# A change to a kernel

A Trainium2 kernel in Tile. Each change is traced through the code before it is run; then its result is given, and at the end why.

## The inputs

From the reference program:

~~~python
kernel_name = 'mk_xattn_ffn_d2_seqx_r4_9ff374'
~~~

The reference program's inputs, by name, type and shape:

~~~text
x: float32 [2, 512, 1024]
ctx_4096: float32 [2, 1024, 1024]
mask_BxSxS2_ff0: float32 [2, 512, 1024]
L0_xattn_x1_scale: float32 [1]
L0_xattn_x1_zp: float32 [1]
L0_xattn_x2_scale: float32 [1]
L0_xattn_x2_zp: float32 [1]
L0_ffn_W: float32 [1024, 1024]
L0_ffn_b: float32 [1024]
L0_ffn_A: float32 [8, 16, 1024]
L0_ffn_B: float32 [8, 1024, 16]
L0_ffn_router_W: float32 [8, 1024]
L0_ffn_router_b: float32 [8]
L1_xattn_wq: float32 [1024, 4096]
L1_xattn_wk: float32 [1024, 1024]
L1_xattn_wv: float32 [1024, 1024]
L1_xattn_wo: float32 [4096, 1024]
L1_ffn_W_up: float32 [1024, 1024]
L1_ffn_gate_w: float32 [4, 1024]
L1_ffn_expert_bias: float32 [4]
L1_ffn_lora_A: float32 [4, 8, 1024]
L1_ffn_lora_B: float32 [4, 1024, 8]
~~~

## The kernel

This version passes the check below.

~~~python
from contextlib import ExitStack
from itertools import chain
import numpy as np
import concourse.bass as bass
import concourse.tile as tile
from concourse import mybir
from concourse._compat import with_exitstack
from concourse.bass import ts
from concourse.masks import make_identity
F32 = mybir.dt.float32
BF16 = mybir.dt.bfloat16
AF = mybir.ActivationFunctionType
ALU = mybir.AluOpType
AX = mybir.AxisListType
P = 128
B, S, D = 2, 512, 1024
S2 = 1024
NH, NKV, DH = 32, 8, 128
GRP = NH // NKV
E0, R0 = 8, 16
E1, R1 = 4, 8
Q_START, Q_END = 179, S - 1
LORA_SCALING = 2.0
EPS = 1e-5
QMAX = 255.0
RND = 12582912.0
QMID = 128.0
NT = S // P
NC = D // P
NKT = S2 // P
HALF = 512
ATT_SCALE = float(np.float32(1.0) / np.sqrt(np.float32(DH)))
@with_exitstack
def decoder_kernel(
    ctx: ExitStack,
    tc: tile.TileContext,
    x_in: bass.AP,
    ctx_in: bass.AP,
    ctxT_in: bass.AP,
    maskT_in: bass.AP,
    qparams: dict,
    w0T: bass.AP,
    b0: bass.AP,
    a0T: bass.AP,
    bl0T: bass.AP,
    r0T: bass.AP,
    rb0: bass.AP,
    wq: bass.AP,
    wk: bass.AP,
    wv: bass.AP,
    wo: bass.AP,
    wupT: bass.AP,
    gaT: bass.AP,
    ebias: bass.AP,
    bl1T: bass.AP,
    cos_in: bass.AP,
    sin_in: bass.AP,
    out: bass.AP,
):
    nc = tc.nc
    const = ctx.enter_context(tc.tile_pool(name="const", bufs=1))
    sb = ctx.enter_context(tc.tile_pool(name="sb", bufs=1))
    ps = ctx.enter_context(tc.tile_pool(name="ps", bufs=2, space=bass.MemoryType.PSUM))
    dr = ctx.enter_context(tc.tile_pool(name="dr", bufs=1, space=bass.MemoryType.DRAM))
    n_tiles = [0]
    def new(shape, tag, bufs, dtype=F32):
        n_tiles[0] += 1
        return sb.tile(list(shape), dtype, tag=tag, name=f"{tag}_{n_tiles[0]}", bufs=bufs)
    def u8(shape, dtype=F32):
        return new(shape, "u8", 14, dtype)
    def u4(shape, dtype=F32):
        return new(shape, "u4", 17, dtype)
    def u2(shape, dtype=F32):
        return new(shape, "u2", 10, dtype)
    def small(shape):
        return new(shape, "small", 16)
    def ps_wide():
        n_tiles[0] += 1
        return ps.tile([P, D], F32, tag="wide", name=f"wide_{n_tiles[0]}", bufs=2)
    def ps_b(shape=(P, HALF), dtype=F32):
        n_tiles[0] += 1
        return ps.tile(list(shape), dtype, tag="b", name=f"b_{n_tiles[0]}", bufs=4)
    def ps_tr():
        return ps_b((P, 4, P))
    def spill(shape, name):
        return dr.tile(list(shape), F32, tag=name, name=name, bufs=1)
    ident = const.tile([P, P], F32, name="ident")
    make_identity(nc, ident)
    eps_t = const.tile([P, 1], F32, name="eps_t")
    nc.gpsimd.memset(eps_t, EPS)
    prefer = const.tile([P, E1], F32, name="prefer")
    for e in range(E1):
        nc.gpsimd.memset(prefer[:, e : e + 1], float(E1 - e))
    sel = const.tile([P, E0], F32, name="sel")
    nc.vector.tensor_reduce(sel, ident.rearrange("p (e r) -> p e r", r=R0), AX.X, ALU.add)
    qp = {}
    for name, ap in qparams.items():
        t = const.tile([P, 1], F32, name=f"qp_{name}")
        nc.gpsimd.dma_start(t, ap.partition_broadcast(P))
        qp[name] = t
    for side in ("x1", "x2"):
        t = const.tile([P, 1], F32, name=f"qp_inv_{side}")
        nc.vector.reciprocal(t, qp[f"{side}_scale"])
        qp[f"{side}_inv"] = t
    c_x1 = const.tile([P, 1], F32, name="c_x1")
    c_x2 = const.tile([P, 1], F32, name="c_x2")
    for c_t, side in ((c_x1, "x1"), (c_x2, "x2")):
        nc.vector.tensor_scalar(c_t, qp[f"{side}_zp"], -1.0, QMID, ALU.mult, ALU.add)
    kc2 = const.tile([P, 1], F32, name="kc2")
    nc.vector.tensor_scalar_mul(kc2, c_x2, float(D))
    s12 = const.tile([P, 1], F32, name="s12")
    nc.vector.tensor_tensor(s12, qp["x1_scale"], qp["x2_scale"], ALU.mult)
    ident_b = const.tile([P, P], BF16, name="ident_b")
    nc.vector.tensor_copy(ident_b, ident)
    ones_b = const.tile([P, P], BF16, name="ones_b")
    nc.vector.memset(ones_b, 1.0)
    rb_t = const.tile([P, E0], F32, name="rb_t")
    nc.gpsimd.dma_start(rb_t, rb0.partition_broadcast(P))
    eb_t = const.tile([P, E1], F32, name="eb_t")
    nc.gpsimd.dma_start(eb_t, ebias.partition_broadcast(P))
    r0_t = const.tile([P, NC, E0], F32, name="r0_t")
    nc.gpsimd.dma_start(r0_t, r0T.rearrange("(c p) e -> p c e", p=P))
    NGA = E1 + E1 * R1
    ga_t = const.tile([P, NC, NGA], F32, name="ga_t")
    nc.gpsimd.dma_start(ga_t, gaT.rearrange("(c p) e -> p c e", p=P))
    cos_t = [const.tile([P, HALF], F32, name="cos_t"), None]
    sin_t = [const.tile([P, HALF], F32, name="sin_t"), None]
    evac = [0]
    def copy_out(dst, src):
        evac[0] += 1
        if evac[0] % 2:
            nc.scalar.copy(dst, src)
        else:
            nc.vector.tensor_copy(dst, src)
    def moments(x_t, mv):
        stats = small([P, 2, 6])
        for i in range(2):
            nc.vector.bn_stats(stats[:, i, :], x_t[:, ts(i, HALF)])
        nc.vector.bn_aggr(mv, stats)
    def scaled(x_t, mean, rstd):
        h = u4([P, D])
        nc.vector.tensor_scalar(h, x_t, mean, rstd, ALU.subtract, ALU.mult)
        return h
    def layernorm(x_t):
        mv = small([P, 2])
        moments(x_t, mv)
        rstd = small([P, 1])
        nc.scalar.activation(rstd, mv[:, 1:2], AF.Sqrt, bias=eps_t)
        nc.vector.reciprocal(rstd, rstd)
        return scaled(x_t, mv[:, 0:1], rstd)
    def all_moments(b):
        mv, ready = small([P, NT, 2]), []
        for t in range(NT):
            moments(rows(b, t), mv[:, t, :])
            yield ready
        rstd = small([P, NT])
        nc.scalar.activation(rstd, mv[:, :, 1], AF.Sqrt, bias=eps_t)
        yield ready
        nc.vector.reciprocal(rstd, rstd)
        ready += [(mv[:, t, 0:1], rstd[:, t : t + 1]) for t in range(NT)]
        yield ready
    def quantized(dst, src, side):
        nc.vector.tensor_scalar(
            src, src, qp[f"{side}_inv"], qp[f"{side}_zp"], ALU.mult, ALU.add
        )
        nc.vector.tensor_scalar(src, src, 0.0, QMAX, ALU.max, ALU.min)
        nc.vector.tensor_scalar(dst, src, RND, RND + QMID, ALU.add, ALU.subtract)
    def transposed(src, dsts):
        tr = ps_wide().rearrange("p (i n) -> p i n", n=P)
        for i in range(NC):
            nc.tensor.transpose(tr[:, i, :], src[:, ts(i, P)], ident)
        nc.scalar.copy(dsts[0], tr[:, 0:4, :])
        nc.vector.tensor_copy(dsts[1], tr[:, 4:8, :])
    def rope(dst, acc, half, scale):
        for _ in rope_steps(dst, acc, half, scale, nc.vector):
            pass
    def rope_steps(dst, acc, half, scale, eng):
        rot = u2([P, HALF])
        nc.scalar.activation(rot[0:64, :], acc[64:128, :], AF.Copy, scale=scale)
        nc.scalar.activation(rot[64:128, :], acc[0:64, :], AF.Copy, scale=scale)
        yield
        nc.vector.scalar_tensor_tensor(
            dst, acc, scale, cos_t[half], ALU.mult, ALU.mult
        )
        eng.tensor_tensor(rot, rot, sin_t[half], ALU.mult)
        eng.tensor_tensor(dst, dst, rot, ALU.add)
    def left_sums(eng, *args):
        return last_of(left_steps(eng, *args))
    def right_sums(eng, *args):
        return last_of(right_steps(eng, *args))
    def last_of(steps):
        for result in steps:
            pass
        return result
    def left_steps(eng, a11, a12, a21, a22, fresh):
        s1 = fresh()
        eng.tensor_tensor(s1, a21, a22, ALU.add)
        yield
        s2 = fresh()
        eng.tensor_tensor(s2, s1, a11, ALU.subtract)
        yield
        eng.tensor_tensor(a21, a11, a21, ALU.subtract)
        yield
        s4 = fresh()
        eng.tensor_tensor(s4, a12, s2, ALU.subtract)
        yield [a11, a12, s4, a22, s1, s2, a21]
    def right_steps(eng, b11, b12, b21, b22, fresh):
        t1 = fresh()
        eng.tensor_tensor(t1, b12, b11, ALU.subtract)
        yield
        t2 = fresh()
        eng.tensor_tensor(t2, b22, t1, ALU.subtract)
        yield
        eng.tensor_tensor(b12, b22, b12, ALU.subtract)
        yield
        t4 = fresh()
        eng.tensor_tensor(t4, b21, t2, ALU.subtract)
        yield [b11, b21, b22, t4, t1, t2, b12]
    def seven(product, emit):
        banks = {}
        for i in (1, 2, 6, 7, 5, 4, 3):
            first = {2: 1, 4: 7, 3: 5}.get(i, i)
            if i == first:
                banks[i] = ps_b()
            acc = banks[first]
            product(i, acc, i == first)
            if i == 1:
                u, c22, c21 = u2([P, HALF]), None, None
                nc.scalar.copy(u, acc)
            elif i == 2:
                emit(0, 0, acc)
            elif i == 6:
                nc.vector.tensor_tensor(u, u, acc, ALU.add)
            elif i == 7:
                c22 = u2([P, HALF])
                nc.vector.tensor_tensor(c22, u, acc, ALU.add)
            elif i == 5:
                nc.vector.tensor_tensor(c22, c22, acc, ALU.add)
                emit(1, 1, c22)
            elif i == 4:
                c21 = u2([P, HALF])
                nc.vector.tensor_tensor(c21, u, acc, ALU.add)
                emit(1, 0, c21)
            else:
                nc.vector.tensor_tensor(u, u, acc, ALU.add)
                emit(0, 1, u)
            yield
    def seven_onto(product, place, order=(1, 6, 2, 7, 5, 4, 3), u_first=False):
        banks = {}
        places = {2: (0, 0), 7: (1, 1), 5: (1, 1), 4: (1, 0), 3: (0, 1)}
        def add(c, what):
            nc.gpsimd.tensor_tensor(c, c, what, ALU.add)
        for i in order:
            first = {2: 1, 4: 7, 3: 5}.get(i, i)
            if i == first:
                banks[i] = ps_b()
            acc = banks[first]
            product(i, acc, i == first)
            if i == 1:
                u = u2([P, HALF])
                nc.scalar.copy(u, acc)
            elif i == 6:
                nc.vector.tensor_tensor(u, u, acc, ALU.add)
                if u_first:
                    for k in (5, 4, 3):
                        add(place(*places[k]), u)
            else:
                c = place(*places[i])
                nc.vector.tensor_tensor(c, c, acc, ALU.add)
                if i != 2 and i != 7 and not u_first:
                    add(c, u)
            yield
    def pair(a, b):
        for _ in range(2):
            next(a)
            yield
            next(b)
            yield
        yield from a
        yield from b
    def weave(main, side, every, skip=0):
        for i, _ in enumerate(main):
            if i >= skip and (i - skip) % every == 0:
                next(side, None)
    def advance(stretches, n):
        for _ in range(n):
            next(stretches)
    def accumulate(acc, pairs, start):
        for k, (lhsT, rhs) in enumerate(pairs):
            nc.tensor.matmul(
                acc,
                lhsT,
                rhs,
                start=start and k == 0,
                stop=k == len(pairs) - 1,
                skip_group_check=True,
            )
    def quad_weights(dram, q):
        raw = []
        for mh in range(2):
            for ch in range(2):
                w = u4([P, 4, 256])
                nc.sync.dma_start(w, dram[q, mh, ch])
                raw.append(w)
        return quad_sums(raw)
    def quad_sums(raw):
        return left_sums(nc.vector, *raw, lambda: u4([P, 4, 256]))
    x = [None] * B
    def rows(b, t):
        return x[b][t // 2][:, t % 2, :]
    def halves():
        return [u8([P, 2, D]) for _ in range(2)]
    kT_d = [[spill([P, S2], f"kT{b}_{g}") for g in range(NKV)] for b in range(B)]
    v_d = [[spill([P, NKT, 256], f"v{b}_{g}") for g in range(NKV // 2)] for b in range(B)]
    x_d = [[spill([P, 2, D], f"x{b}_{i}") for i in range(2)] for b in range(B)]
    q_d = [[spill([P, S], f"q{b}_{hd}") for hd in range(NH)] for b in range(B)]
    wo_d = [{i: spill([P, 2, HALF], f"wo{g}_{i}") for i in (4, 5, 6, 7)} for g in range(NKV)]
    def context_quarter(b, ch, kh, queue):
        t = u8([P, 4, HALF])
        queue.dma_start(
            t,
            ctxT_in[b, ts(ch, 4 * P), ts(kh, HALF)].rearrange("(c p) n -> p c n", p=P),
        )
        return t
    def context_sums(quarters):
        return right_sums(nc.vector, *quarters, lambda: u8([P, 4, HALF]))
    def quantized_product(b):
        x[b] = halves()
        for t in range(NT):
            nc.sync.dma_start(rows(b, t), x_in[b, ts(t, P), :])
        q2 = [u8([P, 4, D], BF16) for _ in range(2)]
        for k in range(NKT):
            c_t = u4([P, D])
            nc.sync.dma_start(c_t, ctx_in[b, ts(k, P), :])
            quantized(q2[k // 4][:, k % 4, :], c_t, "x2")
            if k % 2:
                yield
        x1T = u8([P, NC, S], BF16)
        rsum, l1s = [], []
        def turned(t):
            tr = ps_wide().bitcast(BF16)[:, 0 : NC * P].rearrange("p (c n) -> p c n", c=NC)
            for c in range(NC):
                nc.tensor.transpose(tr[:, c, :], l1s[t][:, ts(c, P)], ident_b)
            copy_out(x1T[:, :, ts(t, P)], tr)
        for t in range(NT):
            h = layernorm(rows(b, t))
            l1 = u2([P, D], BF16)
            quantized(l1, h, "x1")
            r = small([P, 1])
            nc.scalar.activation(h, l1, AF.Copy, accum_out=r)
            nc.vector.tensor_scalar(r, r, c_x2, None, ALU.mult)
            rsum.append(r)
            l1s.append(l1)
            if t > 1:
                turned(t - 2)
            yield
        turned(NT - 2)
        yield
        turned(NT - 1)
        cs = ps_wide()
        for n in range(2):
            for k in range(NKT):
                nc.tensor.matmul(
                    cs[:, ts(n, HALF)],
                    ones_b,
                    q2[k // 4][:, k % 4, ts(n, HALF)],
                    start=(k == 0),
                    stop=(k == NKT - 1),
                )
        csum = u4([P, D])
        nc.vector.tensor_scalar(csum, cs, kc2, c_x1, ALU.add, ALU.mult)
        yield
        for t in range(NT):
            acc = ps_wide()
            for n in range(2):
                for c in range(NC):
                    nc.tensor.matmul(
                        acc[:, ts(n, HALF)],
                        x1T[:, c, ts(t, P)],
                        q2[c // 4][:, c % 4, ts(n, HALF)],
                        start=(c == 0),
                        stop=(c == NC - 1),
                    )
            y = u4([P, D])
            nc.vector.scalar_tensor_tensor(y, acc, rsum[t], csum, ALU.add, ALU.add)
            xs = rows(b, t)
            nc.vector.scalar_tensor_tensor(xs, y, s12, xs, ALU.mult, ALU.add)
            yield
    def keys(b, q, ctx_ops, w):
        def group(m):
            def product(i, acc, start):
                accumulate(
                    acc,
                    [(w[i - 1][:, c, ts(m, P)], ctx_ops[i - 1][:, c, :]) for c in range(4)],
                    start,
                )
            def emit(i, j, src):
                dst = u2([P, HALF]) if (i, j) == (0, 0) else src
                rope(dst, src, j, 1.0)
                nc.sync.dma_start(kT_d[b][4 * q + 2 * i + m][:, ts(j, HALF)], dst)
            return seven(product, emit)
        return group(0), group(1)
    def values(b, q, ctx_ops, w):
        def blocks(kp):
            def product(i, acc, start):
                for n in range(2):
                    accumulate(
                        acc[:, ts(n, 256)],
                        [
                            (ctx_ops[i - 1][:, c, ts(2 * kp + n, P)], w[i - 1][:, c, :])
                            for c in range(4)
                        ],
                        start and n == 0,
                    )
            def emit(i, j, src):
                if (i, j) == (0, 0):
                    dst = u2([P, HALF])
                    nc.scalar.copy(dst, src)
                    src = dst
                nc.sync.dma_start(
                    v_d[b][2 * q + i][:, 4 * j + 2 * kp : 4 * j + 2 * kp + 2, :],
                    src.rearrange("p (k n) -> p k n", k=2),
                )
            return seven(product, emit)
        return blocks(0), blocks(1)
    def transposed_norm(b, places, ready=None):
        h = None
        for t in range(NT + 1):
            ahead = None
            if t < NT:
                ahead = scaled(rows(b, t), *ready[t]) if ready else layernorm(rows(b, t))
            if t:
                transposed(h, [places[j][t - 1] for j in range(2)])
            h = ahead
            yield
    def normed(b, tile, n, ready=None):
        if n == 2:
            hs = [tile([P, 4, S]) for _ in range(2)]
            quarters = [[hs[ch][:, :, ts(th, 256)] for ch in range(2)] for th in range(2)]
        else:
            quarters = [[tile([P, 4, 256]) for _ in range(2)] for _ in range(2)]
        steps = transposed_norm(
            b,
            [[quarters[t // 2][j][:, :, ts(t % 2, P)] for t in range(NT)] for j in range(2)],
            ready,
        )
        return quarters, steps
    def token_sums(quarters, fresh):
        return left_sums(
            nc.vector, quarters[0][0], quarters[0][1], quarters[1][0], quarters[1][1], fresh
        )
    def chunk(quarters, c, t):
        return quarters[t // 2][c // 4][:, c % 4, ts(t % 2, P)]
    def matrix(dram, tile, n):
        parts = []
        for i in range(4 // n):
            quarters = []
            for ch in range(2):
                for nh in range(2):
                    t = tile([P, n, HALF])
                    nc.sync.dma_start(
                        t,
                        dram[4 * P * ch + n * P * i : 4 * P * ch + n * P * (i + 1), ts(nh, HALF)].rearrange(
                            "(c p) n -> p c n", p=P
                        ),
                    )
                    quarters.append(t)
            parts.append(right_sums(nc.vector, *quarters, lambda: tile([P, n, HALF])))
        return lambda i, c: parts[c // n][i - 1][:, c % n, :]
    def linear(b, h_ops, w_ops, tT, bl):
        def blocks(s):
            lora = {2: (0, 0), 4: (1, 0), 5: (1, 1), 3: (2, 1)}
            def product(i, acc, start):
                pairs = [
                    (h_ops[i - 1][:, c, ts(s, P)], w_ops(i, c))
                    for c in range(4)
                ]
                if i in lora:
                    th, nh = lora[i]
                    pairs.append((tT()[th][:, ts(s, P)], bl[:, ts(nh, HALF)]))
                accumulate(acc, pairs, start)
            return seven_onto(
                product,
                lambda i, j: rows(b, 2 * i + s)[:, ts(j, HALF)],
                (1, 2, 6, 7, 5, 4, 3),
                True,
            )
        return pair(blocks(0), blocks(1))
    def split_tokens(tT, diff):
        nc.vector.tensor_tensor(diff, tT[:, 0:256], tT[:, 256:S], ALU.subtract)
        return tT[:, 0:256], tT[:, 256:S], diff
    def routed(b, quarters, a_t, b_t, result):
        for t in range(NT):
            nc.gpsimd.tensor_tensor(rows(b, t), rows(b, t), b_t, ALU.add)
        qm = small([P, 2, NC])
        for j in range(2):
            cs = slice(4 * j, 4 * j + 4)
            nc.vector.tensor_reduce(
                qm[:, 0, cs], quarters[0][j][:, :, Q_START:], AX.X, ALU.add
            )
            nc.vector.tensor_reduce(
                qm[:, 1, cs], quarters[1][j][:, :, : Q_END - 256], AX.X, ALU.add
            )
        nc.vector.tensor_tensor(qm[:, 0, :], qm[:, 0, :], qm[:, 1, :], ALU.add)
        nc.vector.tensor_scalar_mul(qm[:, 0, :], qm[:, 0, :], 1.0 / (Q_END - Q_START))
        yield
        yield
        racc = ps_b()
        for c in range(NC):
            nc.tensor.matmul(
                racc[:, :E0],
                qm[:, 0, c : c + 1].to_broadcast([P, P]),
                r0_t[:, c, :],
                start=(c == 0),
                stop=(c == NC - 1),
            )
        lg = small([P, E0])
        nc.vector.tensor_tensor(lg, racc[:, :E0], rb_t, ALU.add)
        nmx = small([P, 1])
        nc.vector.tensor_reduce(nmx, lg, AX.X, ALU.max, negate=True)
        ssum = small([P, 1])
        nc.scalar.activation(lg, lg, AF.Exp, bias=nmx, accum_out=ssum)
        nc.vector.reciprocal(ssum, ssum)
        nc.vector.tensor_tensor(lg, lg, sel, ALU.mult)
        rt = small([P, 1])
        nc.vector.tensor_reduce(rt, lg, AX.X, ALU.add)
        nc.vector.tensor_scalar(rt, rt, ssum, LORA_SCALING, ALU.mult, ALU.mult)
        yield
        yield
        yield
        tacc = ps_b()
        for th in range(2):
            for c in range(NC):
                nc.tensor.matmul(
                    tacc[:, ts(th, 256)],
                    a_t[:, c, :],
                    quarters[th][c // 4][:, c % 4, :],
                    start=(c == 0),
                    stop=(c == NC - 1),
                )
        tT, diff = u2([P, S]), u2([P, 256])
        nc.vector.tensor_scalar(tT, tacc, rt, None, ALU.mult)
        result[b] = split_tokens(tT, diff)
        yield
    def queries(q, h_ops, w, later=None):
        def head(m):
            def product(i, acc, start):
                accumulate(
                    acc,
                    [(w[i - 1][:, c, ts(m, P)], h_ops[i - 1][:, c, :]) for c in range(4)],
                    start,
                )
            def finish(i, j, src):
                dst = u2([P, HALF]) if (i, j) == (0, 0) else src
                eng = nc.vector if later is None else nc.gpsimd
                yield from rope_steps(dst, src, 0, ATT_SCALE, eng)
                nc.sync.dma_start(q_d[j][4 * q + 2 * i + m], dst)
            def emit(i, j, src):
                steps = finish(i, j, src)
                next(steps)
                if later is None:
                    next(steps, None)
                else:
                    later.append(steps)
            return seven(product, emit)
        return head(0), head(1)
    def output_sums(g):
        raw = []
        for kh in range(2):
            t = u8([P, 2, 2, HALF])
            nc.sync.dma_start(
                t,
                wo[ts(2 * g + kh, 2 * P), :].rearrange("(i p) (j n) -> p j i n", p=P, j=2),
            )
            raw.append(t)
        sums = u8([P, 2, 2, HALF])
        places = iter([sums[:, 0], sums[:, 1], raw[1][:, 0]])
        ops = right_sums(
            nc.vector, raw[0][:, 0], raw[0][:, 1], raw[1][:, 0], raw[1][:, 1], lambda: next(places)
        )
        for i in (4, 5, 6, 7):
            nc.sync.dma_start(wo_d[g][i], ops[i - 1])
    def output_operand(g, i):
        t = u4([P, 2, HALF])
        if i < 4:
            kh, nh = {1: (0, 0), 2: (1, 0), 3: (1, 1)}[i]
            nc.sync.dma_start(
                t,
                wo[ts(2 * g + kh, 2 * P), ts(nh, HALF)].rearrange("(i p) n -> p i n", p=P),
            )
        else:
            nc.sync.dma_start(t, wo_d[g][i])
        return t
    def over_partitions(src, op, negate=False):
        src = src.rearrange("p (q t) -> p t q", t=NT)
        tr = ps_wide()[:, 0:HALF].rearrange("p (t q) -> p t q", t=NT)
        for t in range(NT):
            nc.tensor.transpose(tr[:, t, :], src[:, t, :], ident)
        r = small([P, NT])
        nc.vector.tensor_reduce(r, tr, AX.X, op, negate=negate)
        return r
    def to_row(col):
        n_tiles[0] += 1
        row = dr.tile([S], F32, tag="row", name=f"row_{n_tiles[0]}", bufs=8)
        nc.scalar.dma_start(row.rearrange("(p t) -> p t", t=NT), col)
        return row
    def from_row(row):
        t = u2([P, S])
        nc.scalar.dma_start(t, row.partition_broadcast(P))
        return t
    mask = [None] * 4
    class Head:
        def __init__(self, n, kv, oT):
            self.b, self.hd = n // NH, n % NH
            self.kT, self.v = kv
            self.oT = oT
            self.qT = u2([P, S])
            nc.sync.dma_start(self.qT, q_d[self.b][self.hd])
            self.e = []
        def scores(self, j):
            if j % 2 == 0:
                self.e.append(u8([P, 4, S]))
            sc = ps_wide()
            for n in range(2):
                nc.tensor.matmul(
                    sc[:, ts(n, HALF)],
                    self.kT[:, ts(2 * j + n, P)],
                    self.qT,
                    start=True,
                    stop=True,
                )
            if self.hd == 0:
                mask[j] = u4([P, 2, S])
                nc.sync.dma_start(
                    mask[j],
                    maskT_in[self.b, ts(j, 2 * P), :].rearrange("(k p) q -> p k q", p=P),
                )
            js = slice(2 * (j % 2), 2 * (j % 2) + 2)
            nc.vector.tensor_tensor(
                self.e[j // 2][:, js, :], sc.rearrange("p (k q) -> p k q", k=2), mask[j], ALU.add
            )
        def tree(self):
            e = self.e
            m = self.m = u4([P, 2, S])
            nc.vector.tensor_tensor(m, e[0][:, 0:2, :], e[0][:, 2:4, :], ALU.max)
            yield
            nc.vector.tensor_tensor(m, m, e[1][:, 0:2, :], ALU.max)
            yield
            nc.vector.tensor_tensor(m, m, e[1][:, 2:4, :], ALU.max)
            yield
            nc.vector.tensor_tensor(m[:, 0, :], m[:, 0, :], m[:, 1, :], ALU.max)
            yield
        def turn_maximum(self):
            self.nmx = over_partitions(self.m[:, 0, :], ALU.max, True)
            self.nmx = to_row(self.nmx)
        def turn_sum(self):
            den = over_partitions(self.d[:, 0, :], ALU.add)
            nc.vector.reciprocal(den, den)
            self.den = to_row(den)
        def place_maximum(self):
            self.nmf = ps_b()
            nc.scalar.copy(self.nmf, self.nmx)
        def exponential(self, j):
            e = self.e[j]
            nc.vector.tensor_tensor(
                e, e, self.nmf.unsqueeze(1).to_broadcast([P, 4, S]), ALU.add
            )
            nc.scalar.activation(e, e, AF.Exp)
            if j == 0:
                d = self.d = u4([P, 2, S])
                nc.gpsimd.tensor_tensor(d, e[:, 0:2, :], e[:, 2:4, :], ALU.add)
            else:
                d = self.d
                nc.gpsimd.tensor_tensor(d, d, e[:, 0:2, :], ALU.add)
                nc.gpsimd.tensor_tensor(d, d, e[:, 2:4, :], ALU.add)
                nc.gpsimd.tensor_tensor(d[:, 0, :], d[:, 0, :], d[:, 1, :], ALU.add)
        def attend(self, j):
            if j == 0:
                self.acc = ps_b()
            for k in range(4 * j, 4 * j + 4):
                nc.tensor.matmul(
                    self.acc,
                    self.v[:, k, :],
                    self.e[j][:, k % 4, :],
                    start=(k == 0),
                    stop=(k == NKT - 1),
                )
            if j:
                nc.scalar.copy(self.oT, self.acc)
        def normalize(self):
            nc.gpsimd.tensor_tensor(self.oT, self.oT, self.den, ALU.mult)
    def projection(b, o_ops, w_ops):
        for s in range(2):
            def product(i, acc, start):
                accumulate(
                    acc,
                    [(o_ops[i - 1][:, h, ts(s, P)], w_ops[i][:, h, :]) for h in range(2)],
                    start,
                )
            yield from seven_onto(product, lambda i, j: rows(b, 2 * i + s)[:, ts(j, HALF)])
    def attention(extra):
        total = B * NH
        heads, outs, kv = {}, {}, {}
        stretches = iter(())
        def rotate():
            for rotation in extra["later"]:
                next(rotation, None)
            extra["later"].clear()
        def begin(n):
            if n >= total:
                return
            gg = n // GRP
            if gg not in kv:
                b, g = gg // NKV, gg % NKV
                kT = u4([P, S2])
                nc.sync.dma_start(kT, kT_d[b][g])
                v = u4([P, NKT, DH])
                nc.sync.dma_start(v, v_d[b][g // 2][:, :, ts(g % 2, DH)])
                kv[gg] = kT, v
                outs[gg] = u8([P, GRP, S])
            heads[n] = Head(n, kv[gg], outs[gg][:, n % GRP, :])
        begin(0)
        for n in range(-2, total + GRP + 1):
            new, mid, old = heads.get(n + 2), heads.get(n + 1), heads.get(n)
            begin(n + 3)
            if new:
                for j in range(4):
                    new.scores(j)
            yield
            if n - 1 in heads:
                heads.pop(n - 1).normalize()
            if n == GRP - 1 or n == NH:
                x[n // NH] = halves()
                for t, d in zip(x[n // NH], x_d[n // NH]):
                    nc.sync.dma_start(t, d)
            if GRP <= n <= total and n % GRP == 0:
                oT = outs.pop(n // GRP - 1)
                sums = u8([P, 3, 2, 256])
                places = iter(range(3))
                o_ops = left_sums(
                    nc.gpsimd,
                    oT[:, 0:2, 0:256],
                    oT[:, 2:4, 0:256],
                    oT[:, 0:2, 256:S],
                    oT[:, 2:4, 256:S],
                    lambda: sums[:, next(places)],
                )
                following = n // GRP - 1, o_ops
            tree = new.tree() if new else iter(())
            k = (n - 1) % GRP
            if n > GRP and k == 0:
                gg, o_ops = following
                stretches = projection(gg // NKV, o_ops, dict(w_ops))
            for _ in range(3 + k % 2 if n > GRP else 0):
                next(stretches, None)
                next(tree, None)
            if n > GRP and gg + 1 < B * NKV:
                for i in {2: (1, 6, 2), 3: (7, 5, 4, 3)}.get(k, ()):
                    w_ops[i] = output_operand((gg + 1) % NKV, i)
            for _ in range(extra.pop(n, 0)):
                for _ in range(2):
                    next(tree, None)
                next(extra["products"])
            if n == GRP:
                w_ops = {i: output_operand(0, i) for i in (1, 6, 2, 7, 5, 4, 3)}
            for _ in tree:
                pass
            yield
            if mid:
                mid.place_maximum()
            if old:
                old.turn_sum()
            elif new:
                new.turn_maximum()
            rotate()
            if old:
                old.attend(0)
            if mid:
                mid.exponential(0)
            if old:
                old.den = from_row(old.den)
                if new:
                    new.turn_maximum()
            if mid:
                mid.exponential(1)
            if new:
                new.nmx = from_row(new.nmx)
            if old:
                old.attend(1)
            yield
    def gated(quarters):
        zT, diff = u2([P, S]), u2([P, 256])
        zs = []
        for _ in range(2):
            z2 = u2([P, 2, P])
            nc.gpsimd.memset(z2, 0.0)
            zs += [z2[:, 0], z2[:, 1]]
        yield
        banks = [ps_b((P, 2, 256)) for _ in range(2)]
        for t in range(NT):
            gacc = banks[t % 2][:, t // 2, :]
            for c in range(NC):
                nc.tensor.matmul(
                    gacc[:, :NGA],
                    chunk(quarters, c, t),
                    ga_t[:, c, :],
                    start=(c == 0),
                    stop=(c == NC - 1),
                )
            lg = small([P, E1])
            nc.vector.tensor_tensor(lg, gacc[:, :E1], eb_t, ALU.add)
            mx = small([P, 1])
            nc.vector.tensor_reduce(mx, lg, AX.X, ALU.max)
            nc.vector.tensor_tensor(lg, lg, mx.to_broadcast([P, E1]), ALU.is_equal)
            nc.vector.tensor_tensor(lg, lg, prefer, ALU.mult)
            nc.vector.tensor_reduce(mx, lg, AX.X, ALU.max)
            nc.vector.tensor_tensor(lg, lg, mx.to_broadcast([P, E1]), ALU.is_equal)
            nc.vector.tensor_tensor(
                zs[t][:, : E1 * R1].rearrange("p (e r) -> p e r", r=R1),
                gacc[:, E1:NGA].rearrange("p (e r) -> p e r", r=R1),
                lg.unsqueeze(2).to_broadcast([P, E1, R1]),
                ALU.mult,
            )
            yield
        tr = ps_tr()
        for t, z in enumerate(zs):
            nc.tensor.transpose(tr[:, t, :], z, ident)
        nc.vector.tensor_copy(zT, tr.rearrange("p t n -> p (t n)"))
        yield split_tokens(zT, diff)
    ctx.enter_context(tc.manual_schedule(engines={mybir.EngineType.PE}))
    wk_raw = [[u4([P, 4, 256]) for _ in range(4)] for _ in range(2)]
    ctx_raw = [u8([P, 4, HALF]) for _ in range(4)]
    def load_weight(q, mh, ch):
        nc.sync.dma_start(wk_raw[q][2 * mh + ch], wk[q, mh, ch])
    def load_context(queue, ch, kh, cs):
        queue.dma_start(
            ctx_raw[2 * ch + kh][:, cs, :],
            ctxT_in[0, ts(ch, 4 * P), ts(kh, HALF)].rearrange("(c p) n -> p c n", p=P)[:, cs, :],
        )
    for c in range(4):
        cs = slice(c, c + 1)
        nc.sync.dma_start(wk_raw[0][0][:, cs, :], wk[0, 0, 0][:, cs, :])
        load_context(nc.scalar, 0, 0, cs)
    load_weight(0, 0, 1)
    load_context(nc.scalar, 1, 0, slice(0, 2))
    load_context(nc.sync, 1, 0, slice(2, 4))
    load_weight(1, 0, 0)
    load_weight(1, 0, 1)
    nc.sync.dma_start(cos_t[0], cos_in[:, 0:HALF])
    nc.sync.dma_start(sin_t[0], sin_in[:, 0:HALF])
    for ch in range(2):
        load_weight(0, 1, ch)
        load_context(nc.sync, ch, 1, slice(0, 4))
    late = u4([P, 2, HALF])
    nc.sync.dma_start(late[:, 0, :], cos_in[:, HALF:S2])
    nc.sync.dma_start(late[:, 1, :], sin_in[:, HALF:S2])
    cos_t[1], sin_t[1] = late[:, 0, :], late[:, 1, :]
    for ch in range(2):
        load_weight(1, 1, ch)
    ctx_ops = [ctx_raw[0], ctx_raw[2]] + [None] * 5
    w = [wk_raw[q][0:2] + [None] * 5 for q in range(2)]
    first = [keys(0, q, ctx_ops, w[q]) for q in range(2)]
    with tc.manual_schedule(engines={mybir.EngineType.DVE}):
        rights = right_steps(nc.vector, *ctx_raw, lambda: u8([P, 4, HALF]))
        lefts = left_steps(nc.vector, *wk_raw[0], lambda: u4([P, 4, 256]))
        advance(rights, 2)
        advance(lefts, 2)
        for g in first[0]:
            next(g)
        next(first[0][0])
        next(rights)
        next(lefts)
        next(first[0][1])
        w[0][:] = next(lefts)
        ctx_ops[:] = next(rights)
        for _ in range(2):
            for g in first[1]:
                next(g)
    w[1][:] = quad_sums(wk_raw[1])
    side = chain(quantized_product(0), quantized_product(1))
    for b in range(B):
        if b == 1:
            ctx_raw = [context_quarter(1, ch, kh, nc.scalar) for ch in range(2) for kh in range(2)]
            w = quad_weights(wk, 0)
            ctx_ops = context_sums(ctx_raw)
        for i, stage in enumerate((keys, keys, values, values)):
            if b == 0 and i < 2:
                main = chain(*first[i])
            else:
                main = pair(*stage(b, i % 2, ctx_ops, w))
            weave(main, side, 2, 8 if b == 0 and i == 0 else 0)
            if i < 3 and (b, i) != (0, 0):
                w = quad_weights((wk, wv)[(i + 1) // 2], (i + 1) % 2)
            if i == 1 and b == 1:
                for _ in side:
                    pass
                ab_t = u8([P, 2, D])
                a_t, b_t = ab_t[:, 0].rearrange("p (c m) -> p c m", c=NC), ab_t[:, 1]
                nc.sync.dma_start(a_t, a0T.rearrange("(c p) m -> p c m", p=P))
                nc.gpsimd.dma_start(b_t, b0.partition_broadcast(P))
                tT = [None] * B
                hs, steps = normed(0, u8, 2)
                side = chain(steps, routed(0, hs, a_t, b_t, tT))
    for _ in side:
        pass
    def eights():
        places = (t[:, 2 * i : 2 * i + 2, :] for t in (u8([P, 4, S]), u8([P, 4, S])) for i in range(2))
        return lambda: next(places).rearrange("p c (i n) -> p (c i) n", i=2)
    hb = [[], []]
    def query_norm(b):
        hb[b] = [u8([P, 4, S]) for _ in range(2)]
        return transposed_norm(
            b, [[hb[b][j][:, :, ts(t, P)] for t in range(NT)] for j in range(2)]
        )
    bl_t = u8([P, D])
    nc.sync.dma_start(bl_t, bl0T)
    w_ops = matrix(w0T, u4, 2)
    for b in range(B):
        main = linear(b, token_sums(hs, eights()), w_ops, lambda: tT[b], bl_t)
        if b == 0:
            hs, steps = normed(1, u8, 2)
            side = chain(steps, routed(1, hs, a_t, b_t, tT))
        else:
            side = query_norm(0)
        weave(main, side, 1 + b, 3)
        for _ in side:
            pass
    def put_away(b):
        for t, d in zip(x[b], x_d[b]):
            nc.sync.dma_start(d, t)
    put_away(0)
    w = [quad_weights(wq, 0), quad_weights(wq, 1)]
    side = query_norm(1)
    h_ops = [hb[0][0], hb[0][1]] + [None] * 5
    early = [head for q in range(2) for head in queries(q, h_ops, w[q])]
    for _ in range(2):
        for head in early:
            next(head)
            next(side, None)
    put_away(1)
    h_ops[:] = right_sums(
        nc.vector, hb[0][0], hb[1][0], hb[0][1], hb[1][1], lambda: u8([P, 4, HALF])
    )
    later = []
    for q in range(NH // 4):
        heads = (
            early[2 * q : 2 * q + 2]
            if q < 2
            else queries(q, h_ops, w, later if q == NH // 4 - 1 else None)
        )
        main = chain(*heads) if q < 2 else pair(*heads)
        for g in ((0,), (1,), (2,), (3,), (4,), (5,), (6, 7), ())[q]:
            output_sums(g)
        if q < NH // 4 - 1:
            for _ in main:
                pass
            if q > 0:
                w = quad_weights(wq, q + 1)
    extra = {-2: 3, -1: 3, 0: 2, 1: 2, 2: 2, 3: 1, 4: 1}
    steps = attention({**extra, "products": main, "later": later})
    stats = all_moments(0)
    last = {"zT": [None] * B, "w": [None] * 7, "h": [None] * 7}
    def turn_away():
        last["ready"] = next(stats)
        put_away(0)
        hs = [u8([P, 4, S]) for _ in range(2)]
        last["hs"] = [[hs[ch][:, :, ts(th, 256)] for ch in range(2)] for th in range(2)]
    def fetch_half(i):
        last["rows"] = u8([P, 2, D])
        nc.sync.dma_start(last["rows"], x_d[0][i])
    def scale_row(t):
        mean, rstd = last["ready"][t]
        r = last["rows"][:, t % 2, :]
        nc.vector.tensor_scalar(r, r, mean, rstd, ALU.subtract, ALU.mult)
    def turn_row(t):
        transposed(
            last["rows"][:, t % 2, :],
            [last["hs"][t // 2][j][:, :, ts(t % 2, P)] for j in range(2)],
        )
    def fetch_weight(i, ch, nh):
        t = last["w"][i - 1] = u8([P, 4, HALF])
        nc.sync.dma_start(
            t,
            wupT[ts(ch, 4 * P), ts(nh, HALF)].rearrange("(c p) n -> p c n", p=P),
        )
    def fetch_rows():
        x[0] = halves()
        for t, d in zip(x[0], x_d[0]):
            nc.sync.dma_start(t, d)
    def begin_map():
        hs = last["hs"]
        last["h"][:2] = hs[0]
        last["gates"] = gated(hs)
        next(last["gates"])
    hooks = {(42, 0): [lambda: next(stats)], (42, 1): [turn_away]}
    for t in range(NT):
        hooks[(38 + t, 1)] = [lambda: next(stats)]
    for i in range(2):
        n = 44 + 4 * i
        hooks[(n, 2)] = [lambda i=i: fetch_half(i)]
        hooks[(n + 1, 1)] = [lambda i=i: scale_row(2 * i)]
        hooks[(n + 2, 1)] = [lambda i=i: turn_row(2 * i), lambda i=i: scale_row(2 * i + 1)]
        hooks[(n + 3, 1)] = [lambda i=i: turn_row(2 * i + 1)]
    hooks[(61, 2)] = [
        lambda: fetch_weight(1, 0, 0),
        lambda: fetch_weight(2, 1, 0),
        fetch_rows,
        begin_map,
    ]
    hooks[(62, 1)] = [lambda: advance(last["gates"], 4)]
    hooks[(62, 2)] = [
        lambda: fetch_weight(7, 0, 1),
        lambda: fetch_weight(3, 1, 1),
    ]
    with tc.manual_schedule(
        engines={
            mybir.EngineType.DVE,
            mybir.EngineType.Activation,
            mybir.EngineType.Pool,
        }
    ):
        for i in range(3 * (B * NH + 2)):
            next(steps)
            n, phase = divmod(i, 3)
            for act in hooks.get((n - 2, phase), ()):
                act()
            if (n - 2, phase) == (63, 1):
                zTs = [next(last["gates"]), None]
                h_ops, parts = last["h"], last["w"]
                w_ops = lambda i, c: parts[i - 1][:, c, :]
                bl_t = u4([P, D])
                nc.sync.dma_start(bl_t, bl1T)
                main = linear(0, h_ops, w_ops, lambda: zTs[0], bl_t)
                advance(main, 2)
    h_ops[:] = token_sums(last["hs"], lambda: u4([P, 4, 256]))
    for _ in range(2):
        next(steps)
    parts[:] = right_sums(
        nc.vector, parts[0], parts[6], parts[1], parts[2], lambda: u8([P, 4, HALF])
    )
    advance(main, 5)
    for _ in steps:
        pass
    hs, norms = normed(1, u4, 4)
    gates = gated(hs)
    def turned_and_gated():
        next(norms)
        next(gates)
        yield
        next(norms)
        yield
        for _ in range(3):
            next(norms)
            next(gates)
            yield
        next(gates)
        yield
    side = turned_and_gated()
    weave(main, side, 1)
    for _ in side:
        pass
    for t in range(NT):
        nc.sync.dma_start(out[0, ts(t, P), :], rows(0, t))
    main = linear(1, token_sums(hs, lambda: u4([P, 4, 256])), w_ops, lambda: zTs[1], bl_t)
    advance(main, 2)
    zTs[1] = next(gates)
    for _ in main:
        pass
    for t in (0, 2, 3):
        nc.sync.dma_start(out[1, ts(t, P), :], rows(1, t))
    for i in range(2):
        nc.sync.dma_start(out[1, ts(1, P), ts(i, HALF)], rows(1, 1)[:, ts(i, HALF)])
def rope_tables():
    inv = (1.0 / np.float32(10000.0) ** (np.arange(0, DH, 2, dtype=np.float32) / DH)).astype(
        np.float32
    )
    ang = np.arange(S2, dtype=np.float32)[None, :] * inv[:, None]
    cos, sin = np.cos(ang), np.sin(ang)
    return (
        np.ascontiguousarray(np.concatenate([cos, cos]), np.float32),
        np.ascontiguousarray(np.concatenate([-sin, sin]), np.float32),
    )
def kernel(**inputs):
    import concourse.bacc as bacc
    from concourse.bass_utils import run_bass_kernel_spmd
    a = {k: np.asarray(v) for k, v in inputs.items()}
    cos, sin = rope_tables()
    lora1 = np.zeros((P, D), np.float32)
    lora1[: E1 * R1] = a["L1_ffn_lora_B"].transpose(0, 2, 1).reshape(E1 * R1, D)
    def by_quad(w):
        n = w.shape[1] // HALF
        return w.reshape(2, 4, P, n, 2, HALF // 2).transpose(3, 4, 0, 2, 1, 5)
    given = {
        "x_in": a["x"],
        "ctx_in": a["ctx_4096"],
        "ctxT_in": a["ctx_4096"].transpose(0, 2, 1),
        "maskT_in": a["mask_BxSxS2_ff0"].transpose(0, 2, 1),
        "x1_scale": a["L0_xattn_x1_scale"],
        "x1_zp": a["L0_xattn_x1_zp"],
        "x2_scale": a["L0_xattn_x2_scale"],
        "x2_zp": a["L0_xattn_x2_zp"],
        "w0T": a["L0_ffn_W"].T,
        "b0": a["L0_ffn_b"],
        "a0T": a["L0_ffn_A"].reshape(E0 * R0, D).T,
        "bl0T": a["L0_ffn_B"].transpose(0, 2, 1).reshape(E0 * R0, D),
        "r0T": a["L0_ffn_router_W"].T,
        "rb0": a["L0_ffn_router_b"],
        "wq": by_quad(a["L1_xattn_wq"]),
        "wk": by_quad(a["L1_xattn_wk"]),
        "wv": by_quad(a["L1_xattn_wv"]),
        "wo": a["L1_xattn_wo"],
        "wupT": a["L1_ffn_W_up"].T,
        "gaT": np.concatenate(
            [a["L1_ffn_gate_w"].T, a["L1_ffn_lora_A"].reshape(E1 * R1, D).T], axis=1
        ),
        "ebias": a["L1_ffn_expert_bias"],
        "bl1T": lora1,
        "cos_in": cos,
        "sin_in": sin,
    }
    nc = bacc.Bacc("TRN2", target_bir_lowering=False, num_devices=1)
    arrays, aps = {}, {}
    for name, arr in given.items():
        arr = np.ascontiguousarray(arr)
        arrays[f"in_{name}_dram"] = arr
        aps[name] = nc.dram_tensor(
            f"in_{name}_dram", arr.shape, mybir.dt.from_np(arr.dtype), kind="ExternalInput"
        ).ap()
    qparams = {k: aps.pop(k) for k in ("x1_scale", "x1_zp", "x2_scale", "x2_zp")}
    y = nc.dram_tensor("out_0_dram", (B, S, D), F32, kind="ExternalOutput").ap()
    with tile.TileContext(nc) as tc:
        decoder_kernel(tc, qparams=qparams, out=y, **aps)
    r = run_bass_kernel_spmd(nc, [arrays], core_ids=[0])
    return r.results[0]["out_0_dram"]
~~~

## The check

Each version is built for the chip and then run in the instruction-level simulator with its race detector on. The run must end, and the outputs must be finite and agree with the reference within bounds. A version can fail by a data race, a semaphore race, a deadlock, NaN or inf, wrong values, a read of memory that it has not written, or a refusal by the build. The simulator fills memory that was never written with NaN and refuses most reads of bytes that still belong to an earlier tile. Tile gives a tile its slot at its first write; tiles of one tag take their slots in the order in which the code first writes them, while other ready work may be reordered; a deadlock over slots is found when the kernel is built. The race detector takes semaphore waits and drains, with what follows from them, as order. Queue order serves between TensorE's matmuls and transposes, except in the row-tile case below; on another engine it does not order a compute instruction's write after an earlier compute instruction's read, whatever the distance. It also counts as data races, when nothing orders them, two engines on one PSUM bank and 32-partition quadrant, reads included; two matmuls from different row tiles of one tiling mode into one bank and quadrant; and two Pool instructions in which different Q7 cores both read or both write the same 16 partitions, the cores being counted from each operand's start partition. A wait on an engine's compute instruction covers its earlier compute instructions. Most reads of SBUF or PSUM bytes last written under another tensor's name are refused, padding included.

## Change 1, to the kernel above

~~~diff
--- before.py
+++ after.py
@@ -469,7 +469,7 @@
         return lambda i, c: parts[c // n][i - 1][:, c % n, :]
     def linear(b, h_ops, w_ops, tT, bl):
         def blocks(s):
-            lora = {2: (0, 0), 4: (1, 0), 5: (1, 1), 3: (2, 1)}
+            lora = {} if tT is None else {2: (0, 0), 4: (1, 0), 5: (1, 1), 3: (2, 1)}
             def product(i, acc, start):
                 pairs = [
                     (h_ops[i - 1][:, c, ts(s, P)], w_ops(i, c))
@@ -789,24 +789,34 @@
                 old.attend(1)
             yield
     def gated(quarters):
-        zT, diff = u2([P, S]), u2([P, 256])
-        zs = []
-        for _ in range(2):
-            z2 = u2([P, 2, P])
-            nc.gpsimd.memset(z2, 0.0)
-            zs += [z2[:, 0], z2[:, 1]]
-        yield
-        banks = [ps_b((P, 2, 256)) for _ in range(2)]
-        for t in range(NT):
-            gacc = banks[t % 2][:, t // 2, :]
+        zT = u2([P, S])
+        zs = [z[:, i] for z in (u2([P, 2, P]), u2([P, 2, P])) for i in range(2)]
+        acc, sums = ps_b(), u2([P, S])
+        parts = [slice(64 * i, 64 * i + NGA) for i in range(2)]
+        for th in range(2):
             for c in range(NC):
                 nc.tensor.matmul(
-                    gacc[:, :NGA],
-                    chunk(quarters, c, t),
+                    acc[parts[c % 2], ts(th, 256)],
                     ga_t[:, c, :],
-                    start=(c == 0),
-                    stop=(c == NC - 1),
-                )
+                    quarters[th][c // 4][:, c % 4, :],
+                    start=(c < 2),
+                    stop=(c >= NC - 2),
+                )
+            for part in parts:
+                nc.scalar.copy(sums[part, ts(th, 256)], acc[part, ts(th, 256)])
+            yield
+        turned = ps_b((P, NT, P))
+        for t in range(NT):
+            for i, part in enumerate(parts):
+                nc.tensor.matmul(
+                    turned[:, t, :NGA],
+                    sums[part, ts(t, P)],
+                    ident[part, part],
+                    start=(i == 0),
+                    stop=(i == 1),
+                )
+        for t in range(NT):
+            gacc = turned[:, t, :]
             lg = small([P, E1])
             nc.vector.tensor_tensor(lg, gacc[:, :E1], eb_t, ALU.add)
             mx = small([P, 1])
@@ -815,18 +825,35 @@
             nc.vector.tensor_tensor(lg, lg, prefer, ALU.mult)
             nc.vector.tensor_reduce(mx, lg, AX.X, ALU.max)
             nc.vector.tensor_tensor(lg, lg, mx.to_broadcast([P, E1]), ALU.is_equal)
-            nc.vector.tensor_tensor(
-                zs[t][:, : E1 * R1].rearrange("p (e r) -> p e r", r=R1),
-                gacc[:, E1:NGA].rearrange("p (e r) -> p e r", r=R1),
-                lg.unsqueeze(2).to_broadcast([P, E1, R1]),
-                ALU.mult,
-            )
-            yield
+            for k in range(4):
+                nc.vector.tensor_tensor(
+                    zs[t][:, ts(k, E1 * R1)].rearrange("p (e r) -> p e r", r=R1),
+                    gacc[:, E1:NGA].rearrange("p (e r) -> p e r", r=R1),
+                    lg.unsqueeze(2).to_broadcast([P, E1, R1]),
+                    ALU.mult,
+                )
+        yield
         tr = ps_tr()
         for t, z in enumerate(zs):
             nc.tensor.transpose(tr[:, t, :], z, ident)
         nc.vector.tensor_copy(zT, tr.rearrange("p t n -> p (t n)"))
-        yield split_tokens(zT, diff)
+        yield zT
+    def add_lora(b, zT, bl):
+        K = E1 * R1
+        for i in range(2):
+            accs = [ps_wide() for _ in range(2)]
+            for k in range(4):
+                j, nh = k // 2, k % 2
+                nc.tensor.matmul(
+                    accs[j][:, ts(nh, HALF)],
+                    zT[ts(k, K), ts(2 * i + j, P)],
+                    bl[ts(k, K), ts(nh, HALF)],
+                    start=True,
+                    stop=True,
+                )
+            for j in range(2):
+                xs = rows(b, 2 * i + j)
+                nc.vector.tensor_tensor(xs, xs, accs[j], ALU.add)
     ctx.enter_context(tc.manual_schedule(engines={mybir.EngineType.PE}))
     wk_raw = [[u4([P, 4, 256]) for _ in range(4)] for _ in range(2)]
     ctx_raw = [u8([P, 4, HALF]) for _ in range(4)]
@@ -991,7 +1018,6 @@
         hs = last["hs"]
         last["h"][:2] = hs[0]
         last["gates"] = gated(hs)
-        next(last["gates"])
     hooks = {(42, 0): [lambda: next(stats)], (42, 1): [turn_away]}
     for t in range(NT):
         hooks[(38 + t, 1)] = [lambda: next(stats)]
@@ -1007,7 +1033,7 @@
         fetch_rows,
         begin_map,
     ]
-    hooks[(62, 1)] = [lambda: advance(last["gates"], 4)]
+    hooks[(62, 1)] = [lambda: advance(last["gates"], 3)]
     hooks[(62, 2)] = [
         lambda: fetch_weight(7, 0, 1),
         lambda: fetch_weight(3, 1, 1),
@@ -1025,12 +1051,13 @@
             for act in hooks.get((n - 2, phase), ()):
                 act()
             if (n - 2, phase) == (63, 1):
-                zTs = [next(last["gates"]), None]
+                zT = next(last["gates"])
                 h_ops, parts = last["h"], last["w"]
                 w_ops = lambda i, c: parts[i - 1][:, c, :]
                 bl_t = u4([P, D])
-                nc.sync.dma_start(bl_t, bl1T)
-                main = linear(0, h_ops, w_ops, lambda: zTs[0], bl_t)
+                for k in range(4):
+                    nc.sync.dma_start(bl_t[ts(k, E1 * R1), :], bl1T[: E1 * R1, :])
+                main = linear(0, h_ops, w_ops, None, None)
                 advance(main, 2)
     h_ops[:] = token_sums(last["hs"], lambda: u4([P, 4, 256]))
     for _ in range(2):
@@ -1041,15 +1068,15 @@
     advance(main, 5)
     for _ in steps:
         pass
+    add_lora(0, zT, bl_t)
     hs, norms = normed(1, u4, 4)
     gates = gated(hs)
     def turned_and_gated():
         next(norms)
-        next(gates)
-        yield
-        next(norms)
-        yield
-        for _ in range(3):
+        yield
+        for _ in range(2):
+            next(norms)
+            yield
             next(norms)
             next(gates)
             yield
@@ -1061,9 +1088,11 @@
         pass
     for t in range(NT):
         nc.sync.dma_start(out[0, ts(t, P), :], rows(0, t))
-    main = linear(1, token_sums(hs, lambda: u4([P, 4, 256])), w_ops, lambda: zTs[1], bl_t)
+    main = linear(1, token_sums(hs, lambda: u4([P, 4, 256])), w_ops, None, None)
     advance(main, 2)
-    zTs[1] = next(gates)
+    zT = next(gates)
+    advance(main, 2)
+    add_lora(1, zT, bl_t)
     for _ in main:
         pass
     for t in (0, 2, 3):
~~~

### Trace

1. Hunks in order.
- `linear`: `lora` is empty when `tT is None`.
- `gated`: memsets and `diff` removed. New `acc` (tag `b`, [128,512] fp32, one bank) and `sums` (u2). Gate matmuls write `acc[0:36]` and `acc[64:100]`, since NGA = 4 + 32 = 36. ScalarE copies them to `sums`. Matmuls against `ident[part, part]` write `turned` (tag `b`, [128,4,128], one bank). `zs[t]` is written four times, 32 columns each. The generator yields `zT`.
- New `add_lora`: two `ps_wide` tiles per trip, four K=32 matmuls, VectorE adds into `rows`.
- `begin_map` loses a `next`; hook (62,1) advances 3.
- At (63,1): `bl_t` is loaded as four 32-partition copies; `linear` gets no LoRA.
- Tail: `add_lora(0,…)`, new `turned_and_gated` counts, `add_lora(1,…)`.

2. `linear` with `None`. `if i in lora` is never true, so neither `tT()` nor `bl` is touched. The layer-0 call passes a lambda and keeps its dictionary.

3. Generator counts. `gated` now yields at th=0, th=1, after the gating loop, then `zT`: four yields. Batch 0: `advance(…, 3)` plus one `next` at (63,1) makes 4. Batch 1: `turned_and_gated` calls `next(norms)` 1 + 2·2 = 5 = NT+1 times and `next(gates)` 2 + 1 = 3 times, and the later `zT = next(gates)` is the fourth. The first `next(gates)` follows three `norms` steps (t=0,1,2), which transposed tokens 0 and 1, so `quarters[0]` is complete for th=0. The second follows t=4, which transposed token block 3. `token_sums` overwrites `a21` only after both gate stretches are traced. `advance(main,2)` twice stays inside the 14 steps of `pair`.

4. Gate matmuls into `acc`. lhsT `ga_t[:, c, :]` is [128,36], rhs [128,256], both starting at partition 0, so all 16 share one row tile. c=0 writes partitions 0–35 (quadrants 0,1) with start, c=1 writes 64–99 (quadrants 2,3) with start. Does the second start clear the first group's bits? The Trainium skill, "PSUM — Partial Sum Buffer", states that the clear covers the bank only on the quadrants written; {0,1} and {2,3} are disjoint, so c=2,4,6 add onto c=0 and c=3,5,7 onto c=1. For th=1, c=0 clears bits for the whole bank on quadrants 0,1, but the th=0 groups ended at c=6,7 and only bits are cleared; the data in columns 0–255 stay. The ScalarE copy of columns 0–255 and the th=1 matmuls are two engines on one bank, a pair Tile serialises.

5. Reads of `sums`. Written: partitions 0–35 and 64–99, columns 0–255 then 256–511. Read: `sums[part, ts(t, P)]`, t=0..3, columns 0–511, same partitions. Every byte read has a writer under that name. `ident[64:100, 64:100]` starts at partition 64, like its lhsT.

6. Matmuls into `turned`. By hand for t=0:
- i=0: lhsT `sums[0:36, 0:128]`, rhs `ident[0:36, 0:36]`, K=36, operands from partition 0, out `turned[:, 0, 0:36]`, start.
- i=1: lhsT `sums[64:100, 0:128]`, rhs `ident[64:100, 64:100]`, K=36, operands from partition 64, same output, accumulating.

The Trainium skill, "TensorE: Matmul & The Clock Gate", states that the tile's row comes from where lhsT and rhs start in SBUF, and that matmuls in distinct row groups run concurrently, starts a few ns apart. So i=0 is row tile 0 and i=1 row tile 64; both have K=36 and M=128, hence one tiling mode. Both write all 128 partitions, four quadrants, of one bank: `turned` is 4·128·4 = 2048 bytes per partition.

Is there anything between them but queue order? They are adjacent TensorE instructions. The operand wait of i=1 is on the ScalarE copy into `sums[64:100]`, which says nothing about matmul i=0 completing. Tile gives two TensorE instructions queue order only, and `tc.manual_schedule(engines={PE})` fixes issue order, not completion. The check excludes row tiles from queue order and names exactly this pair. The PSUM page cited in step 4 warns that different row tiles may not use one bank at once and that software must synchronise them; it records collision errors for such writes. The pattern repeats for t=1,2,3, and also between i=1 of one t and i=0 of the next: eight alternating matmuls in one bank with no wait. This is a data race on every schedule, first met at hook (62,1).

7. Values of `turned`, race aside. t=1's start clears bits for the bank after t=0's group is finished; data stay. Each block holds the even-c sum plus the odd-c sum, transposed: tokens on partitions, 36 columns. Reads `gacc[:, :4]` and `gacc[:, 4:36]` stay within written columns, with one PSUM input per VectorE instruction.

8. Removed memsets. `zs[t][:, ts(k, 32)]`, k=0..3, covers columns 0–127, so the transposes read only written bytes. The GpSimd writes carried no wait that another tile relied on; the order on `zs` is now VectorE write, then TensorE read, tracked by Tile. `zT` rows 32k..32k+31 each hold a copy of z.

9. `add_lora`, trip i=0: k=0 → `accs[0][:, 0:512]`, rows 0–31; k=1 → `accs[0][:, 512:1024]`, rows 32–63; k=2 → `accs[1][:, 0:512]`, rows 64–95; k=3 → `accs[1][:, 512:1024]`, rows 96–127. A wide tile is 4096 bytes, two banks, so four row tiles go to four different banks, each 512 columns. Trip i=1 reuses the two slots after the VectorE reads release them, and k maps to the same half. Operand starts 0/32/64/96 are allowed tile positions. `bl_t` has all 128 partitions written by four disjoint DMAs from `bl1T[:32]`. Token block 2i+j and column half nh each get the LoRA term once; it is added to `rows`, where additions commute with those of `linear`. No fault here.

10. Slots. Tag `wide` has 2 slots and `add_lora` holds both, released by its own adds, which depend only on earlier-traced writes to `rows`. Tag `b` has 4: at (62,1), `acc` and `turned` replace the two old `banks`, and `acc` is free once the copies finish. For batch 1, `acc` now lives across weave steps beside the banks of `linear`: after `advance(main, 7)` each block holds about one open bank, giving roughly three live. Tag u2 trades `diff` for the shorter-lived `sums`; `zs` get slots at their later first write. A full count of u2 and u4 was not formed; no cycle is evident, and `bl_t` lives slightly shorter than before.

11. Weighing. Counts, coverage and values close in steps 2–5 and 7–9. A slot deadlock or a builder refusal would come earlier, at build, but no printed line shows one. The unordered writes from row tiles 0 and 64 into the single bank of `turned` (step 6) occur on every schedule. The forecast is a data race reported there.

Verdict before the run: it fails with a data race (chance of passing: 7 in 100).

### Result

The version failed with a data race.

~~~text
PsumBankConflict: PSUM bank conflict (core 0): PE WRITE(b_2307_9879) and the earlier PE WRITE(b_2307_9879) both use PSUM bank 2, partitions 0-31, and nothing orders them: the earlier instruction is PE instruction #3839 and engine PE is only synchronized with PE instructions through #3830. PSUM collision: two Tensor Engine matmuls from different row tiles (stationary operands at SBUF partitions 0 and 64, tiling mode 64x128) write the same PSUM bank quadrant (partitions 0-127 and 0-127) without ordering. The PE array runs different row tiles of one tiling mode concurrently; on trn2 this is NRT error 1004 (PSUM_COLLISION) at 4 or more fp32 columns per matmul and silently wrong sums at 1-2 columns.
Prior Instruction I-9880 :  PE Matmult out=[dt.float32@b_2307_9879_set:[[512, 128], [1, 36]]] in=[dt.float32@ident_66_set:[[128, 36], [1, 36]], dt.float32@u2_2306_9858_set:[[512, 36], [1, 128]]] start_tensor_calc=True stop_tensor_calc=False tile_size=(64, 128) tile_position=(0, 0) 
Current Instruction I-9881 :  PE Matmult out=[dt.float32@b_2307_9879_set:[[512, 128], [1, 36]]] in=[dt.float32@ident_66_set+8256:[[128, 36], [1, 36]], dt.float32@u2_2306_9858_set+32768:[[512, 36], [1, 128]]] start_tensor_calc=False stop_tensor_calc=True tile_size=(64, 128) tile_position=(64, 0) 
~~~

## Trying a fix

Step 6 found this: I-9880 and I-9881, tile_position (0, 0) and (64, 0), both write b_2307_9879, the `turned` bank, with PE synchronized only through #3830. Both parities' sums must start at partition 0, so that one row tile serves all eight matmuls; `add_lora` already separates its banks.

~~~diff
--- before.py
+++ after.py
@@ -792,5 +792,5 @@
         zT = u2([P, S])
         zs = [z[:, i] for z in (u2([P, 2, P]), u2([P, 2, P])) for i in range(2)]
-        acc, sums = ps_b(), u2([P, S])
+        acc, sums = ps_b(), [u2([P, S]) for _ in range(2)]
         parts = [slice(64 * i, 64 * i + NGA) for i in range(2)]
         for th in range(2):
@@ -803,14 +803,14 @@
                     stop=(c >= NC - 2),
                 )
-            for part in parts:
-                nc.scalar.copy(sums[part, ts(th, 256)], acc[part, ts(th, 256)])
+            for half, part in zip(sums, parts):
+                nc.scalar.copy(half[:NGA, ts(th, 256)], acc[part, ts(th, 256)])
             yield
         turned = ps_b((P, NT, P))
         for t in range(NT):
-            for i, part in enumerate(parts):
+            for i, half in enumerate(sums):
                 nc.tensor.matmul(
                     turned[:, t, :NGA],
-                    sums[part, ts(t, P)],
-                    ident[part, part],
+                    half[:NGA, ts(t, P)],
+                    ident[:NGA, :NGA],
                     start=(i == 0),
                     stop=(i == 1),
~~~

All eight matmuls into `turned` now read from partition 0, so queue order serves, and the two parities still add up. The ScalarE copy from partition 64 to 0 has the form `rope_steps` uses. One more u2 tile lives until those matmuls, which depend only on earlier work, so a slot cycle is unlikely. A fault hidden behind the first, in `add_lora` or the batch 1 slots, is the main risk. Chance of passing: 83 in 100.

The patched version passed the check.

The run confirms that the pair no longer conflicts and that nothing behind it fails the check; the patched version was not run on a chip. The patch cures the fault: one row tile writes `turned`, and no wait was added. It gives up the two-row-tile reading of `sums`, with any overlap between those matmuls, and takes a second u2 tile. The accumulation and the four-fold `zs` stay. No other place needs mending.

## Why change 1 failed

The rule is in the check and in the Trainium skill, "PSUM — Partial Sum Buffer": different row tiles of one tiling mode may not use one bank and quadrant at once, and software must order them. The kernel before change 1 has no such pair, since all its matmul operands start at partition 0. A chip would be harmed: the page and the message both give error 1004 at 4 or more fp32 columns, and these matmuls write 36 (not run on a chip).

The trace in hindsight. Step 6 decided it. One detail of step 10 is false: after seven steps of `main`, block 0 has done products 1, 2, 6, 7 and 5 and holds two open banks (those of 7 and 5), while block 1 has done 1 and 2 and holds none. `acc` is first written three steps of `main` later, when block 0 has finished; it then meets block 1's banks of 7 and 5, which again makes three.

The conflicts for t=1..3 were not run, as the simulator stopped at the first pair. The message does not name the batch; hook (62,1) is likely, being traced first.

Step 10 left u2 and u4 uncounted and estimated tag `b`. The failing version was built, so it has no slot deadlock, and the patched version was built with one more u2 tile. The patched version leaves the gate matmuls, generator counts and `add_lora` unchanged, so steps 3, 4 and 9 hold, in the simulator only.

To carry over. When a change adds matmuls with short K whose operands start at different SBUF partitions (such as 0 and 64), check which PSUM bank and quadrants each writes. Two such row tiles of one tiling mode into one bank and quadrant collide under queue order alone, even within one accumulation group.
